# A change to a kernel

A Trainium2 kernel in raw Bass. Each change is traced through the code before it is run; then its result is given, and at the end why.

## The inputs

From the reference program:

~~~python
kernel_name = 'mk_hybrid_d2_jaxref_r8_c39de5'
~~~

The reference program's inputs, by name, type and shape:

~~~text
L0_attn_a_x: float32 [1, 2048, 128]
L0_attn_a_qkv_w: float32 [384, 128]
L0_attn_a_qkv_b: float32 [384]
L0_attn_a_out_w: float32 [128, 128]
L0_attn_a_out_b: float32 [128]
L0_attn_b_wq: float32 [128, 128]
L0_attn_b_bq: float32 [128]
L0_attn_b_wk: float32 [32, 128]
L0_attn_b_bk: float32 [32]
L0_attn_b_wv: float32 [32, 128]
L0_attn_b_bv: float32 [32]
L0_attn_b_wo: float32 [128, 128]
L0_attn_b_bo: float32 [128]
L0_ffn_Wq: float32 [128, 512]
L0_ffn_Wk: float32 [128, 512]
L0_ffn_Wv: float32 [128, 512]
L0_ffn_Wqa: float32 [128, 64]
L0_ffn_Wqb: float32 [64, 512]
L0_ffn_Wka: float32 [128, 64]
L0_ffn_Wkb: float32 [64, 512]
L0_ffn_Wg1a: float32 [128, 16]
L0_ffn_Wg1b: float32 [16, 512]
L0_ffn_bg1: float32 [512]
L0_ffn_Wg2a: float32 [128, 16]
L0_ffn_Wg2b: float32 [16, 512]
L0_ffn_bg2: float32 [512]
L0_ffn_We: float32 [128, 4]
L0_ffn_Wga: float32 [128, 64]
L0_ffn_Wgb: float32 [64, 512]
L0_ffn_norm_w: float32 [64]
L0_ffn_Wo: float32 [512, 128]
L1_attn_a_in_proj_w: float32 [128, 512]
L1_attn_a_conv_w: float32 [256, 1, 4]
L1_attn_a_conv_b: float32 [256]
L1_attn_a_x_proj_w: float32 [256, 40]
L1_attn_a_dt_proj_w: float32 [8, 256]
L1_attn_a_dt_proj_b: float32 [256]
L1_attn_a_A_log: float32 [256, 16]
L1_attn_a_Dparam: float32 [256]
L1_attn_a_out_proj_w: float32 [256, 128]
L1_attn_b_p20_decay_log: float32 [64]
L1_attn_b_p20_theta: float32 [64]
L1_attn_b_ctrl_W: float32 [128, 544]
L1_attn_b_ctrl_b: float32 [544]
L1_attn_b_p20c_W: float32 [128, 384]
L1_attn_b_qconv_w: float32 [128, 4]
L1_attn_b_kconv_w: float32 [128, 4]
L1_attn_b_vconv_w: float32 [128, 4]
L1_attn_b_mnorm_scale: float32 [8]
L1_attn_b_vnorm_scale: float32 [128]
L1_attn_b_ramp_logit: float32 [128]
L1_attn_b_out_W: float32 [256, 128]
L1_attn_b_out_b: float32 [128]
L1_ffn_gate_w: float32 [8, 128]
L1_ffn_gate_bias: float32 [8]
L1_ffn_w1: float32 [8, 128, 128]
L1_ffn_w3: float32 [8, 128, 128]
L1_ffn_w2: float32 [8, 128, 128]
L1_ffn_sw1: float32 [256, 128]
L1_ffn_sw3: float32 [256, 128]
L1_ffn_sw2: float32 [128, 256]
~~~

## The kernel

This version passes the check below. Parts that the changes do not touch are left out, as marked.

~~~python
import math
from contextlib import ExitStack
import concourse.bass as bass
from concourse import mybir
F32 = mybir.dt.float32
BF16 = mybir.dt.bfloat16
ALU = mybir.AluOpType
ACT = mybir.ActivationFunctionType
AX = mybir.AxisListType
N = 2048
D = 128
NT = N // 128
# ... lines 13 to 18 left out
    def inc(self):
        self.made += 1
        return self.sem, self.step
class Queue:
    def __init__(self, engine):
        self.engine, self.past = engine, {}
    def wait_ge(self, signal, n):
        if n > 0 and self.past.get(signal, 0) < n:
            self.past[signal] = n
            if n > signal.given:
                self.engine.wait_ge(signal.sem, (n - signal.given) * signal.step)
# ... lines 30 to 38 left out
    def signals(self, names, step=1):
        return [Signal(self, n + self.uid(), step) for n in names.split()]
# ... lines 41 to 55 left out
        for signals in groups:
# ... lines 57 to 65 left out
def blk(b):
    return slice(b * 512, (b + 1) * 512)
def tile(t):
    return slice(t * 128, (t + 1) * 128)
class LayerNorm:
    def __init__(self, g, mem, banks, x_in=(), pool_from=NB, first=0, ready=None, unread=None, space=None):
        sb = lambda n, s: mem.enter_context(g.nc.sbuf_tensor(f"{n}{g.uid()}", s, F32))
        self.g, self.banks, self.x_in, self.pool_from = g, banks, x_in, pool_from
# ... lines 74 to 81 left out
        self.signals = [Signal(g, n + g.uid(), 1, k) for n, k in given.items()]
# ... lines 83 to 106 left out
        queue, engine, scaled = (g.pool, g.nc.gpsimd, self.scaled_on_pool) if on_pool else (g.dve, g.nc.vector, self.scaled)
# ... lines 108 to 154 left out
    def __init__(self, banks, uses, readers, after=None):
        self.banks, self.uses, self.readers, self.after = banks, uses, readers, after
        self.at = {use: i for i, use in enumerate(uses)}
    def bank(self, u, t):
        return self.banks[self.at[u, t] % len(self.banks)]
# ... lines 160 to 185 left out
def attention(g, w, weights_in, x_in=(), beside=None):
    nc, pe, dve, act, pool, sp = g.nc, g.pe, g.dve, g.act, g.pool, g.sp
    with ExitStack() as mem:
        norm = LayerNorm(g, mem, g.ps[4:8], x_in)
        sb = lambda n, s, d=F32: mem.enter_context(nc.sbuf_tensor(f"{n}{g.uid()}", s, d))
# ... lines 191 to 218 left out
        sums_added, sums_spread, outs_spread, halves_added, sums_inverted, normalised, o_projected, x_added = late
        units = [(0, 0)] + [(1, b) for b in range(NB)] + [(0, b) for b in range(1, NB)]
        half_of = lambda x, k: slice(64 * x, 64 * x + k)
# ... lines 222 to 235 left out
        def bank(*use):
            return Eb[at[use] % 3]
        def bank_read(*use):
            i = at[use] - 3
            if i < 0:
                return (bias_made, 1) if i == -3 else (v_copied, NB)
            what, n, x = uses[i]
            return (exped, 2 * n + x + 1) if what == "exp" else (max_copied, n + 1)
# ... lines 244 to 250 left out
        def on_pe():
# ... lines 252 to 269 left out
            def subtract(n, a):
                pe.wait_ge(choice_made, 4)
                pe.wait_ge((high, mid)[a], n + 1)
                nc.tensor.matmul(unit_bank(n)[:, :], minus[:, :], part[:, n, a, :], start=False, stop=True, skip_group_check=True).then_inc(*subtracted.inc())
# ... lines 274 to 290 left out
            def scores(m, x):
# ... lines 292 to 302 left out
                nc.tensor.matmul(Mb[m % 2][:, blk(x)], Q[p % 2][half_of(x, ROWS), tile(t)], K[p % 2][half_of(x, ROWS), blk(b)], start=True, stop=True).then_inc(*scored.inc())
            def scores_T(n, x):
# ... lines 305 to 307 left out
                pe.wait_ge(*bank_read("exp", n, x))
                nc.tensor.matmul(bank("exp", n, x)[:, :], K[p % 2][half_of(x, ROWS + PARTS), tile(t)], Q[p % 2][half_of(x, ROWS + PARTS), blk(j)],
                                 start=True, stop=True).then_inc(*scored_T.inc())
            def turn_max(s):
                pe.wait_ge(max_split, 4 * (s + 1))
                pe.wait_ge(*bank_read("turn", s, 0))
                nc.tensor.matmul(bank("turn", s, 0)[0:8 * PARTS, 0:128], nparts[:, :, :, :].rearrange("p x r t -> p (x r t)"), g.ident_bf[:, :],
                                 start=True, stop=True).then_inc(*max_turned.inc())
            def values(n, c):
                s, t = n // STAGE, n % STAGE
                cols = slice(256 * c, 256 * c + 256)
                pe.wait_ge(v_copied, NB)
                pe.wait_ge(evacuated, s)
                pe.wait_ge(exped, 2 * (n + 2))
                for x in range(2):
                    for k in range(2):
                        group = 32 * (2 * x + k)
                        i = nc.tensor.matmul(PVb[group:group + VD, cols], V[:, t + k, 2 * (s // NB) + x, :], PT[:, (n + k) % RING, x, cols],
                                             start=(t == 0 and c == 0), stop=(t == STAGE - 2), skip_group_check=True)
                i.then_inc(*valued.inc())
# ... lines 328 to 342 left out
            def make_outs(c):
                s, cols = STAGES - 1, slice(256 * c, 256 * c + 256)
                pe.wait_ge(x_added, 2 * (LAST - 1) + c + 1)
# ... lines 346 to 348 left out
            def project(j, c):
# ... lines 350 to 353 left out
                pe.wait_ge(x_added, 2 * (j - 1) + c + 1)
# ... lines 355 to 412 left out
        def on_dve():
# ... lines 414 to 460 left out
            def add_x(j, c):
# ... lines 462 to 464 left out
                nc.vector.tensor_tensor(x, x, g.ps[2 + c][:, 256:512].rearrange("p (t f) -> p t f", t=2), ALU.add).then_inc(*x_added.inc())
# ... lines 466 to 481 left out
        def on_act():
# ... lines 483 to 501 left out
            def fill_keys(i):
                nc.scalar.copy(K[i][:, :], g.ones_col[:, :].broadcast_to([128, N])).then_inc(*cleared.inc())
# ... lines 504 to 625 left out
        def on_sp():
# ... lines 627 to 637 left out
            def load_keys(loaded, p):
                for x in range(2):
                    h, r = 2 * p + x, 64 * x
                    for rows, parts in ((slice(r, r + 24), 3), (slice(r + 24, r + 40), 2), (slice(r + 40, r + 48), 1)):
                        nc.sync.dma_start(K[p % 2][rows, :], ks[0:parts, bass.ts(h, HD), :]).then_inc(*loaded.inc())
# ... lines 643 to 651 left out
            for s in range(STAGES):
                p = s // NB + 1
                send_negmax(s)
                if s == 0:
# ... lines 656 to 660 left out
                    load_queries(load_q[1], 1, slice(0, N))
# ... lines 662 to 664 left out
                if NB < s < STAGES - NB and s % NB in (1, 2):
# ... lines 666 to 668 left out
                    else:
                        load_queries(load_q[p % 2], p, slice(0, N))
# ... lines 671 to 675 left out
        on_dve()
        on_act()
        g.rest(x_added)
        g.close(early, dmas, main, late, norm.signals, beside.signals if beside else ())
FH, DK = 8, 64
NEXP = 4
# ... lines 682 to 688 stand in the diff
ENTRY_USES = (("turned", 0), ("glow", 0), ("low", 0), ("g0", 0), ("g1", 0), ("mask", 0), ("v", 0), ("klow", 0), ("q2", 0), ("same", 0), ("turned", 1),
              ("cum0", 0), ("cum1", 0), ("glow", 1), ("low", 1), ("k1", 0), ("q1", 0), ("g0", 1), ("g1", 1), ("rows", 0), ("gp", 0), ("logit", 1),
              ("tk1", 0), ("tq1", 0), ("tk0", 0), ("tq0", 0))
def gla_ffn(g, w, weights_in, normed=0):
    nc, pe, dve, act, pool = g.nc, g.pe, g.dve, g.act, g.pool
    with ExitStack() as mem:
# ... lines 695 to 702 stand in the diff
        half, half_dense = sb("half_mask", [128, NT, NEXP, 8]), sb("half_dense", [128, 4, 8])
        eh_rows = sb("exp_half_rows", [128, KD // 2])
        falling = sb("falling", [128, 1, NEXP])
        tri_s = sb("same_expert_tri", [128, NT, 128], BF16)
        cum_s = sb("same_expert_cum", [128, NT, 128])
        two = lambda n, s: [sb(f"{n}{i}", s) for i in range(2)]
        gate, sg = two("out_gateT", [128, 4, 128]), sb("gate_sigmoid", [128, 512])
        v_t, vm = two("v_tile", [128, FH, DK]), two("v_experts", [128, FH, NEXP, DK])
        qg, kg = sb("q_decayed", [128, 2, KD]), two("k_decayed", [128, 2, KD])
        qT, kT = two("q_decayedT", [128, 2, 4, 128]), two("k_decayedT", [128, 2, 4, 128])
        eh = two("exp_second_half", [128, 4, ST])
# ... lines 714 to 716 left out
        sA, sB = sb("scores_dense", [128, 2, 4, 128]), sb("scores_expert", [128, 2, 4, 128])
        SS, U = sb("state_middle", [128, 4, ST, DK]), sb("state_end", [128, 4, ST, DK])
        dec = sb("state_decay", [128, 4, ST])
        qm = sb("q_experts", [128, NEXP, 4, 128])
# ... lines 721 to 723 left out
        every_other = lambda ap, r: ap.rearrange("p (c r y) -> p r c y", r=2, y=128)[:, r, :, :]
        bc = lambda ap: ap.unsqueeze(2).broadcast_to([128, FH, DK])
        half_of = lambda x: slice(64 * x, 64 * x + 64)
        up = lambda ap: ap.unsqueeze(2).broadcast_to([128, ap.shape[1], NEXP])
        Abank, Obank, Dbank = g.ps[3:5], g.ps[5:7], g.ps[7]
# ... lines 729 to 735 stand in the diff
        gate_projected, gate_exped, gate_logged, gate_sigmoid, gate_made = s_gate
        s_gates = g.signals("gate_logits abs_made gate_exp gate_log gates_made cums_made exp_cums halves_made halves_exped halves_turned second_kept")
        gate_logits, abs_made, gate_exp, gate_log, gates_made, cums_made, exp_cums, halves_made, halves_exped, halves_turned, second_kept = s_gates
        s_keys = g.signals("v_made v_copied v_masked k_low k_steps k_exped k_made k_decayed q_low q_kept q_expert q_made q_dense")
        v_made, v_copied, v_masked, k_low, k_steps, k_exped, k_made, k_decayed, q_low, q_kept, q_expert, q_made, q_dense = s_keys
        s_turn = g.signals("k1_turned k1T k0_turned k0T q1_turned q1T q0_turned q0T")
        k1_turned, k1T, k0_turned, k0T, q1_turned, q1T, q0_turned, q0T = s_turn
        s_out = g.signals("decay_made decayed scored scores_masked scores_added experts_spread q_masked out_made out_copied kv_made kv_dense state_added")
        decay_made, decayed, scored, scores_masked, scores_added, experts_spread, q_masked, out_made, out_copied, kv_made, kv_dense, state_added = s_out
# ... lines 745 to 751 stand in the diff
        uses = []
        for t in range(NT):
            tile_uses = [(u, t + USES_AHEAD.get(u, 1)) for u in TILE_USES if t + USES_AHEAD.get(u, 1) < NT]
            if t in LATE_MASKS:
                tile_uses = tile_uses[:-1] + [("mask", LATE_MASKS[t]), tile_uses[-1], ("same", LATE_MASKS[t])]
# ... lines 757 to 762 left out
        bank, bank_read = lambda u, t: part(u, t).bank(u, t), lambda u, t: part(u, t).before(u, t)
        norm.banks = [bank("turned", b) for b in range(NB)]
        gate_bank = lambda t: entry.bank("gp", 0) if t == 0 else Dbank
        first_logits = lambda b: logits[:, 0:EARLY, :] if b == 0 else bank("logit", b)[:, 0:4 * NEXP].rearrange("p (t e) -> p t e", e=NEXP)
        unused = next(k for k in range(3) if ring.banks[k] is not bank("rs", NT - 1) and ring.banks[k] is not bank("out", NT - 1))
        def on_pool():
# ... lines 769 to 775 left out
            nc.gpsimd.memset(half[:, :, :, :], 0.0).then_inc(*masks_begun.inc())
            nc.gpsimd.memset(half_dense[:, :, :], 0.0).then_inc(*masks_begun.inc())
            pool.wait_ge(masks_begun, 2)
            nc.gpsimd.tensor_copy(half_dense[:, 3, 0:2], g.half_col[:, :]).then_inc(*masks_begun.inc())
            for e in range(NEXP):
                i = nc.gpsimd.memset(falling[:, :, e:e + 1], float(NEXP - e))
            i.then_inc(*masks_begun.inc())
            pool.wait_ge(norm.scaled, 4)
            nc.gpsimd.memset(selR[:, :, :], 0.0).then_inc(*constants.inc())
            nc.gpsimd.memset(head_ones[:, :, :], 1.0).then_inc(*constants.inc())
            nc.gpsimd.memset(eh[1][:, :, :], 1.0).then_inc(*zeroed.inc())
            pool.wait_ge(constants, 5)
            nc.gpsimd.affine_select(out=selR[:, :, :], in_=selR[:, :, :], compare_op=ALU.not_equal, fill=1.0, base=0,
                                    pattern=[[-1, NEXP], [0, 128]], channel_multiplier=1).then_inc(*constants.inc())
            nc.gpsimd.affine_select(out=head_ones[:, 0, :], in_=head_ones[:, 0, :], compare_op=ALU.is_ge, fill=0.0, base=63,
# ... lines 791 to 800 stand in the diff
                pool.wait_ge(routed, ROUTED_FIRST if t < EARLY else ROUTED)
                pool.wait_ge(kv_dense, t - 1)
                for e in range(NEXP):
                    i = nc.gpsimd.tensor_scalar(vm[q][:, :, e, :], v_t[q][:, :, :], mask[:, t, e:e + 1], 1.0, ALU.mult, ALU.mult)
                i.then_inc(*v_masked.inc())
            def decay_state(t):
                pool.wait_ge(decay_made, t + 1)
                pool.wait_ge(state_added, 3 * t)
                pool.wait_ge(out_made, t)
                nc.gpsimd.tensor_tensor(SS[:, :, :, :].rearrange("p r s e -> p (r s) e"), U[:, :, :, :].rearrange("p r s e -> p (r s) e"),
                                        dec[:, :, :].rearrange("p r s -> p (r s)").unsqueeze(2).broadcast_to([128, 4 * ST, DK]), ALU.mult).then_inc(*decayed.inc())
            def add_scores(t):
                pool.wait_ge(scores_masked, 4 * t + 4)
                nc.gpsimd.tensor_tensor(sA[:, :, :, :], sA[:, :, :, :], sB[:, :, :, :], ALU.add).then_inc(*scores_added.inc())
            def apply_gate(t):
                pool.wait_ge(squared, t + 1)
                pool.wait_ge(gate_made, t + 1)
# ... lines 818 to 820 left out
            pool.wait_ge(zeroed, 2)
# ... lines 822 to 829 left out
        def on_pe():
            def low_gates(b):
                pe.wait_ge(norm.copied, b + 1)
                pe.wait_ge(*bank_read("glow", b))
                nc.tensor.matmul(bank("glow", b)[0:113, :], w["Wa"][:, 128:241], g.xnT[:, blk(b)], start=True, stop=True).then_inc(*gates_low.inc())
            def low_rank(b):
                pe.wait_ge(*bank_read("low", b))
                nc.tensor.matmul(bank("low", b)[:, :], w["Wa"][:, 0:128], g.xnT[:, blk(b)], start=True, stop=True).then_inc(*low_made.inc())
            def route(b):
                if b > 0:
                    pe.wait_ge(*bank_read("logit", b))
# ... lines 841 to 843 left out
            def turn(b):
                pe.wait_ge(*bank_read("turned", b))
                norm.turn(b)
            def turn_mask(r, b):
                pe.wait_ge(routed, ROUTED_FIRST if b == 0 else ROUTED)
                pe.wait_ge(*r.before("mask", b))
                for c in range(4):
                    i = nc.tensor.transpose(r.bank("mask", b)[0:NEXP, tile(c)], mask[:, 4 * b + c, :], g.ident[:, :])
# ... lines 852 to 858 left out
            def gate_project(t):
                if t == 0:
                    pe.wait_ge(*entry.before("gp", 0))
                else:
                    pe.wait_ge(q_masked, t)
# ... lines 864 to 867 left out
            def gate_logit(t, k):
                u, r = f"g{k}", 64 + 32 * k
                pe.wait_ge(gates_copied, t // 4 + 1)
                pe.wait_ge(*bank_read(u, t))
                nc.tensor.matmul(bank(u, t)[:, :], a2T[r:r + 17, tile(t)], w["Wc"][r:r + 17, :], start=True, stop=True).then_inc(*gate_logits.inc())
            def values(t):
                pe.wait_ge(*bank_read("v", t))
                nc.tensor.matmul(bank("v", t)[:, :], g.xnT[:, tile(t)], w["Wp"][:, 1024:1536], start=True, stop=True).then_inc(*v_made.inc())
            def low_keys(t):
                pe.wait_ge(*bank_read("klow", t))
                pe.wait_ge(low_copied, t // 4 + 1)
                nc.tensor.matmul(bank("klow", t)[:, :], a1T[64:128, tile(t)], w["Wb"][64:128, :], start=True, stop=True).then_inc(*k_low.inc())
            def cumulate(t):
                pe.wait_ge(gates_made, 2 * t + 2)
                pe.wait_ge(same_masked, t // 4 + 1)
                for k, lhs in ((0, g.cum[:, :]), (1, cum_s[:, t, :])):
                    u = f"cum{k}"
                    pe.wait_ge(*bank_read(u, t))
                    nc.tensor.matmul(bank(u, t)[:, :], lhs, gk[t % 2][:, k, :], start=True, stop=True).then_inc(*cums_made.inc())
            def halves(t):
                pe.wait_ge(*bank_read("rows", t))
                pe.wait_ge(masks_begun, 3)
                for r in range(2):
                    for k, lhs in ((0, half_dense[:, :, :]), (1, half[:, t, :, :])):
                        i = nc.tensor.matmul(bank("rows", t)[64 * r + 32 * k:64 * r + 32 * k + 32, 0:KD // 2], lhs.rearrange("p s x -> p (s x)"),
                                             every_other(gk[t % 2][:, k, :], r), start=True, stop=True)
                i.then_inc(*halves_made.inc())
            def turn_halves(t):
                pe.wait_ge(halves_exped, t + 1)
                pe.wait_ge(second_kept, t)
                pe.wait_ge(q_masked, t)
                pe.wait_ge(gate_made, t + 1 if t else 0)
                for c in range(2):
                    i = nc.tensor.transpose(Dbank[:, 256 + 128 * c:384 + 128 * c], eh_rows[:, tile(c)], g.ident[:, :])
                i.then_inc(*halves_turned.inc())
            def keys(t):
                pe.wait_ge(*bank_read("k1", t))
                nc.tensor.matmul(bank("k1", t)[:, :], g.xnT[:, tile(t)], w["Wp"][:, 512:1024], start=True, stop=True).then_inc(*k_made.inc())
            def low_queries(t):
                pe.wait_ge(*bank_read("q2", t))
                nc.tensor.matmul(bank("q2", t)[:, :], a1T[0:64, tile(t)], w["Wb"][0:64, :], start=True, stop=True).then_inc(*q_low.inc())
            def queries(t):
                pe.wait_ge(*bank_read("q1", t))
                nc.tensor.matmul(bank("q1", t)[:, :], g.xnT[:, tile(t)], w["Wp"][:, 0:512], start=True, stop=True).then_inc(*q_made.inc())
            def turn_heads(u, t, src, k):
                pe.wait_ge(*bank_read(u, t))
# ... lines 914 to 916 left out
            def turn_k1(t):
                pe.wait_ge(k_steps, 7 * t + 7)
                turn_heads("tk1", t, kg[t % 2], 1).then_inc(*k1_turned.inc())
            def turn_k0(t):
                pe.wait_ge(k_decayed, t + 1)
                turn_heads("tk0", t, kg[t % 2], 0).then_inc(*k0_turned.inc())
            def turn_q1(t):
                pe.wait_ge(q_expert, t + 1)
                turn_heads("tq1", t, qg, 1).then_inc(*q1_turned.inc())
            def turn_q0(t):
                pe.wait_ge(q_dense, t + 1)
                turn_heads("tq0", t, qg, 0).then_inc(*q0_turned.inc())
            def scores(t, k):
# ... lines 930 to 932 left out
                for y in range(4):
                    for x in range(2):
                        if t == 0 and y == 0 and k == 0:
                            pe.wait_ge(*entry.last(3 + x))
                        if k == 0:
                            pe.wait_ge(state_added, 3 * (t - 1) + x + 1)
                        else:
                            pe.wait_ge(scores_masked, 4 * t + x + 1)
                        i = nc.tensor.matmul(Abank[x][:, tile(y)], kT[q][half_of(x), k, y, :], qT[q][half_of(x), k, y, :], start=True, stop=True)
# ... lines 942 to 972 stand in the diff
                for yy in range(2):
# ... lines 974 to 980 stand in the diff
                for h in range(4 * x, 4 * x + 4):
                    i = nc.tensor.matmul(Abank[x][half_of(h % 2), (h // 2 % 2) * 256:(h // 2 % 2) * 256 + 256], kg[t % 2][:, 1, h * DK:(h + 1) * DK], vm[t % 2][:, h, :, :],
# ... lines 983 to 992 stand in the diff
                pe.wait_ge(*bank_read("rs", t))
                nc.tensor.matmul(bank("rs", t)[:, :], head_ones[:, :, :].rearrange("p x e -> p (x e)"), flat(o_q), start=True, stop=True).then_inc(*sums_made.inc())
            def project(t):
                pe.wait_ge(normalised, t + 1)
                pe.wait_ge(*bank_read("out", t))
# ... lines 998 to 1001 left out
            g.keep_busy(Dbank, 9)
# ... lines 1003 to 1009 left out
            values(0)
# ... lines 1011 to 1014 left out
            g.keep_busy(Dbank, 7)
# ... lines 1016 to 1025 left out
            g.keep_busy(Dbank, 6)
            turn_halves(0)
            turn_k1(0)
            turn_q1(0)
            turn_k0(0)
            turn_q0(0)
            for t in range(NT):
                after = t + 1 < NT
                scores(t, 0)
# ... lines 1035 to 1060 stand in the diff
                    g.keep_busy(ring.banks[unused], 5)
                sum_squares(t)
                if not after:
                    g.keep_busy(ring.banks[unused], 8)
# ... lines 1065 to 1073 stand in the diff
                    turn_mask(ring, LATE_MASKS[t])
                project(t)
                if t in LATE_MASKS:
                    same_expert(ring, LATE_MASKS[t])
                if t == LATE_BLOCKS:
                    turn(2)
# ... lines 1080 to 1084 left out
        def on_dve():
# ... lines 1086 to 1091 left out
            def choose_experts(k, r):
# ... lines 1093 to 1103 left out
                nc.vector.tensor_scalar(rws[:, r], rw[:, r], DK ** -0.5, None, ALU.mult).then_inc(*routed.inc())
                nc.vector.tensor_tensor(mask[:, r, :], prob[:, r, :], up(rw[:, r]), ALU.is_equal).then_inc(*routed.inc())
                dve.wait_ge(routed, done + 8)
                dve.wait_ge(masks_begun, 4)
                nc.vector.tensor_tensor(mask[:, r, :], mask[:, r, :], falling[:, :, :].broadcast_to([128, r.stop - r.start, NEXP]), ALU.mult).then_inc(*routed.inc())
# ... lines 1109 to 1113 left out
                dve.wait_ge(masks_begun, 1)
# ... lines 1115 to 1122 left out
            def weigh_gate(t):
                dve.wait_ge(gate_sigmoid, t + 1)
                dve.wait_ge(gated, t - 1)
                nc.vector.scalar_tensor_tensor(flat(gate[t % 2]), gate_bank(t)[:, :], w["norm"], sg[:, :], ALU.mult, ALU.mult).then_inc(*gate_made.inc())
# ... lines 1127 to 1131 left out
            def subtract_max(t):
# ... lines 1133 to 1138 left out
                nc.vector.tensor_tensor(hv(kg[t % 2][:, 1, :]), hv(ps[:, :]), bc(ks1[:, :]), ALU.subtract).then_inc(*k_steps.inc())
            def normalise_keys(t):
                k, at_ = kg[t % 2], 7 * t
# ... lines 1142 to 1151 left out
                dve.wait_ge(exp_cums, 2 * t + 2)
                nc.vector.tensor_tensor(k[:, 1, :], k[:, 1, :], en[:, 1, :], ALU.mult).then_inc(*k_steps.inc())
            def decay_keys(t):
                dve.wait_ge(k_made, t + 1)
                dve.wait_ge(exp_cums, 2 * t + 1)
                dve.wait_ge(kv_dense, t - 1)
                nc.vector.tensor_tensor(kg[t % 2][:, 0, :], bank("k1", t)[:, :], en[:, 0, :], ALU.mult).then_inc(*k_decayed.inc())
            def expert_queries(t):
                dve.wait_ge(q_kept, t + 1)
                dve.wait_ge(exp_cums, 2 * t + 2)
                nc.vector.tensor_tensor(qg[:, 1, :], qg[:, 1, :], eg[:, 1, :], ALU.mult).then_inc(*q_expert.inc())
            def dense_queries(t):
                dve.wait_ge(q_made, t + 1)
                dve.wait_ge(q0_turned, t)
                nc.vector.scalar_tensor_tensor(qg[:, 0, :], bank("q1", t)[:, :], DK ** -0.5, eg[:, 0, :], ALU.mult, ALU.mult).then_inc(*q_dense.inc())
# ... lines 1167 to 1173 left out
            def mask_scores(t, k):
                dst, mt = ((sA, g.tri[:, :]), (sB, tri_s[:, t, :]))[k]
                for x in range(2):
                    dve.wait_ge(scored, 4 * t + 2 * k + x + 1)
                    dve.wait_ge(out_made, t)
                    nc.vector.tensor_tensor(dst[:, x, :, :], Abank[x][:, :].rearrange("p (h t) -> p h t", h=4),
                                            mt.unsqueeze(1).broadcast_to([128, 4, 128]), ALU.mult).then_inc(*scores_masked.inc())
            def mask_queries(t):
                dve.wait_ge(experts_spread, t + 1)
                dve.wait_ge(q1T, t + 1)
                dve.wait_ge(out_made, t)
                nc.vector.tensor_tensor(qm[:, :, :, :], qT[t % 2][:, 1, :, :].unsqueeze(1).broadcast_to([128, NEXP, 4, 128]),
                                        Dbank[:, :].rearrange("p (e t) -> p e t", e=NEXP).unsqueeze(2).broadcast_to([128, NEXP, 4, 128]), ALU.mult).then_inc(*q_masked.inc())
            def add_state(t, x):
                dve.wait_ge(kv_made, 2 * t + x + 1)
                dve.wait_ge(decayed, t + 1)
                nc.vector.tensor_tensor(U[:, 2 * x:2 * x + 2, 1:ST, :], SS[:, 2 * x:2 * x + 2, 1:ST, :],
# ... lines 1191 to 1197 stand in the diff
                nc.vector.tensor_tensor(flat(o_t), flat(o_t), flat(o_q), ALU.mult).then_inc(*normalised.inc())
            def add_x(t):
                dve.wait_ge(projected, t + 1)
                nc.vector.tensor_tensor(g.x_tok[:, t, :], g.x_tok[:, t, :], bank("out", t)[:, 0:128], ALU.add).then_inc(*x_added.inc())
            first, others = slice(0, EARLY), slice(EARLY, NT)
            norm.statistics(0)
# ... lines 1204 to 1222 left out
            dve.wait_ge(zeroed, 2)
            state_decay(0)
            for t in range(NT):
                after = t + 1 < NT
# ... lines 1227 to 1229 left out
                if after:
                    subtract_max(t + 1)
                    normalise_keys(t + 1)
                    expert_queries(t + 1)
                if t + 2 < NT:
                    finish_gates(t + 2)
# ... lines 1236 to 1247 stand in the diff
                    choose_experts(1, others)
                if t == LATE_BLOCKS:
                    highest_logit(2)
                    highest_logit(3)
                if t in LATE_MASKS:
                    mask_same(ring, LATE_MASKS[t])
        def on_act():
# ... lines 1255 to 1264 left out
            def copy_mask(r, b):
                act.wait_ge(mask_turned, b + 1)
                nc.scalar.copy(maskT[:, blk(b)], r.bank("mask", b)[0:NEXP, :]).then_inc(*mask_copied.inc())
            def sigmoid(t):
                act.wait_ge(gate_projected, t + 1)
                act.wait_ge(gate_made, t)
# ... lines 1271 to 1285 left out
            def copy_values(t):
                act.wait_ge(v_made, t + 1)
                act.wait_ge(kv_dense, t - 1)
                nc.scalar.copy(v_t[t % 2][:, :, :].rearrange("p h e -> p (h e)"), bank("v", t)[:, :]).then_inc(*v_copied.inc())
            def keep_queries(t):
# ... lines 1291 to 1293 left out
                nc.scalar.activation(qg[:, 1, :], bank("q2", t)[:, :], ACT.Copy, scale=rws[:, t:t + 1]).then_inc(*q_kept.inc())
            def exp_keys(t):
                act.wait_ge(k_steps, 7 * t + 2)
                nc.scalar.activation(kg[t % 2][:, 1, :], kg[t % 2][:, 1, :], ACT.Exp).then_inc(*k_exped.inc())
            def exp_cumulated(t):
                for k in range(2):
# ... lines 1300 to 1302 left out
                    nc.scalar.activation(en[:, k, :], bank(f"cum{k}", t)[:, :], ACT.Exp, scale=-1 / 16.0).then_inc(*exp_cums.inc())
            def exp_half(t):
                act.wait_ge(halves_made, t + 1)
                act.wait_ge(halves_turned, t)
                nc.scalar.activation(eh_rows[:, :], bank("rows", t)[:, 0:KD // 2], ACT.Exp, scale=1 / 16.0).then_inc(*halves_exped.inc())
            def copy_k1T(t):
                act.wait_ge(k1_turned, t + 1)
                nc.scalar.copy(kT[t % 2][:, 1, :, :].rearrange("p r t -> p (r t)"), bank("tk1", t)[:, :]).then_inc(*k1T.inc())
            def copy_q1T(t):
                act.wait_ge(q1_turned, t + 1)
                nc.scalar.copy(qT[t % 2][:, 1, :, :].rearrange("p r t -> p (r t)"), bank("tq1", t)[:, :]).then_inc(*q1T.inc())
            def copy_k0T(t):
                act.wait_ge(k0_turned, t + 1)
                nc.scalar.copy(kT[t % 2][:, 0, :, :].rearrange("p r t -> p (r t)"), bank("tk0", t)[:, :]).then_inc(*k0T.inc())
            def copy_q0T(t):
                act.wait_ge(q0_turned, t + 1)
                nc.scalar.copy(qT[t % 2][:, 0, :, :].rearrange("p r t -> p (r t)"), bank("tq0", t)[:, :]).then_inc(*q0T.inc())
            def copy_out(t):
                act.wait_ge(out_made, t + 1)
                act.wait_ge(projected, t)
                for x in range(2):
                    nc.scalar.copy(o_t[:, 2 * x:2 * x + 2, :].rearrange("p y t -> p (y t)"), Obank[x][:, 0:256]).then_inc(*out_copied.inc())
# ... lines 1325 to 1328 left out
            def rms(t):
                act.wait_ge(sums_made, t + 1)
                nc.scalar.activation(flat(o_q), bank("rs", t)[:, :], ACT.Ln, bias=g.eps_ln[:, :], scale=1.0 / DK).then_inc(*sums_log.inc())
# ... lines 1332 to 1343 left out
            copy_values(0)
# ... lines 1345 to 1356 left out
            copy_q1T(0)
            copy_k0T(0)
            copy_q0T(0)
            sigmoid(0)
            for t in range(NT):
# ... lines 1362 to 1369 stand in the diff
                    gate_magnitude(t + 2)
                    softplus(t + 2)
                if after:
                    sigmoid(t + 1)
                if t == LATE_ROUTING:
# ... lines 1375 to 1378 left out
                if after:
# ... lines 1380 to 1395 left out
        g.rest(x_added)
        g.close(s_zero, norm.signals, s_front, s_gate, s_gates, s_keys, s_turn, s_out, s_end)
DI, NS, RANK, CONV = 256, 16, 8, 4
FIRST_USES, FRONT_USES = "v0 v1 xr d0 d1 p2 p3".split(), "v1 xr d0 d1".split()
OUT_AT = 7
def mamba(g, w, weights_in):
    nc, pe, dve, act, pool = g.nc, g.pe, g.dve, g.act, g.pool
    with ExitStack() as mem:
        sb = lambda n, s, d=F32: mem.enter_context(nc.sbuf_tensor(f"{n}{g.uid()}", s, d))
        two = lambda n, s: [sb(f"{n}{i}", s) for i in range(2)]
        xi, res = sb("conv_out", [128, 2, N]), sb("silu_res", [128, 2, N])
        dt, dtx = sb("dt", [128, 2, N]), sb("dt_x", [128, 2, N])
        taps, ones = sb("conv_taps", [128, 2, CONV, 128]), sb("ones_square", [128, 128])
        BC, pick, sel = sb("bc_parts", [96, N], BF16), sb("row_pick", [96, 2 * NS], BF16), sb("row_select", [96, 2 * NS, 128], BF16)
# ... lines 1410 to 1419 left out
        s_const = g.signals("constants selected diagonal_made spread_taps taps_made A_exped A_negated zeroed")
        constants, selected, diagonal_made, spread_taps, taps_made, A_exped, A_negated, zeroed = s_const
# ... lines 1422 to 1426 left out
        b_spread, c_spread, decay_made, c_copied, b_times_x, scanned, carried, c_times_state, summed, y_made, y_gated, last_product, last_gated, out_made, x_added = s_loop
# ... lines 1428 to 1438 left out
        bank, before = lambda u, b: part(u, b).bank(u, b), lambda u, b: part(u, b).before(u, b)
        unit_blk = lambda m: blk(m // NS)
        def on_pool():
            nc.gpsimd.memset(ones[:, :], 1.0).then_inc(*zeroed.inc())
            nc.gpsimd.memset(carry[:, :, :], 0.0).then_inc(*zeroed.inc())
# ... lines 1444 to 1496 left out
        def on_pe():
# ... lines 1498 to 1502 left out
            def convolve(b, c, taps_of):
# ... lines 1504 to 1507 left out
                for q in taps_of:
                    first = max(0, CONV - 1 - q - b * 512)
                    at = b * 512 + first - (CONV - 1 - q)
                    i = nc.tensor.matmul(bank(u, b)[:, first:512], taps[:, c, q, :], g.xnT[:, at:at + 512 - first], start=(q == CONV - 1), stop=(q == 0),
                                         skip_group_check=(b == 0))
                if q == 0:
                    i.then_inc(*conv_made.inc())
            def rows(b):
# ... lines 1516 to 1519 left out
                i.then_inc(*rows_made.inc())
# ... lines 1521 to 1542 left out
            def project_out(b):
# ... lines 1544 to 1548 left out
                i.then_inc(*out_made.inc())
            def project_last():
                b = NB - 1
                pe.wait_ge(*before("out", b))
                for c in range(2):
                    pe.wait_ge(last_gated, c + 1)
                    for t in range(4):
                        i = nc.tensor.matmul(bank("out", b)[:, tile(t)], y[b % 2][:, c, tile(t)], w["out_proj"][:, c, :], start=(c == 0 and t == 0), stop=(c == 1),
                                             skip_group_check=True)
                i.then_inc(*out_made.inc())
            pe.wait_ge(weights_in, weights_in.made)
            pe.wait_ge(zeroed, 1)
# ... lines 1561 to 1602 left out
        def on_dve():
# ... lines 1604 to 1640 left out
            def scan(m):
                n = m % NS
                dve.wait_ge(zeroed, 2)
# ... lines 1644 to 1649 left out
            def finish(b, c):
                dve.wait_ge(summed, 2 * NS * (b + 1) - 1 + c)
                dve.wait_ge(out_made, b - 1)
                nc.vector.scalar_tensor_tensor(y[b % 2][:, c, :], xi[:, c, blk(b)], w["Dp"][:, c:c + 1], Yb[c][:, :], ALU.mult, ALU.add).then_inc(*y_made.inc())
            def add_x(b):
                x = g.x_tok[:, 4 * b:4 * b + 4, :]
                dve.wait_ge(out_made, b + 1)
                nc.vector.tensor_tensor(x, x, bank("out", b).rearrange("p (t f) -> p t f", t=4), ALU.add).then_inc(*x_added.inc())
# ... lines 1658 to 1697 left out
        def on_act():
# ... lines 1699 to 1710 left out
            def copy_rows(b):
                act.wait_ge(rows_made, b + 1)
# ... lines 1713 to 1827 left out
def moe(g, w, weights_in, beside=None, store=None, normed=0, ahead=0):
    nc, pe, dve, act, pool = g.nc, g.pe, g.dve, g.act, g.pool
    with ExitStack() as mem:
        sb = lambda n, s, d=F32: mem.enter_context(nc.sbuf_tensor(f"{n}{g.uid()}", s, d))
# ... lines 1832 to 1843 left out
        constants, table_step = s_const = g.signals("constants table_step")
# ... lines 1845 to 1847 left out
        a_made, b_made, gate_spread, silued, hidden_made, hidden_gated, down_made, block_made, x_added = s_run
# ... lines 1849 to 1871 left out
        def on_pe():
# ... lines 1873 to 1882 left out
            def down_project(r):
# ... lines 1884 to 1888 left out
                pe.wait_ge(x_added, block_of[r] if r < ROUTED_FROM else block_of[r] - 1)
# ... lines 1890 to 1944 left out
        def on_dve():
# ... lines 1946 to 1957 left out
            def add_x(r):
# ... lines 1959 to 1961 left out
                nc.vector.tensor_tensor(x, x, Yb(r), ALU.add).then_inc(*x_added.inc())
# ... lines 1963 to 1994 left out
            def split():
                previous()
                dve.wait_ge(constants, EXPERTS + 1)
                nc.vector.tensor_copy(part(0), m1[:, :, :]).then_inc(*gates_split.inc())
                dve.wait_ge(gates_split, 1)
                nc.vector.tensor_tensor(m1[:, :, :], m1[:, :, :], part(0), ALU.subtract).then_inc(*gates_split.inc())
                dve.wait_ge(gates_split, 2)
                nc.vector.tensor_copy(part(1), m1[:, :, :]).then_inc(*gates_split.inc())
                dve.wait_ge(gates_split, 3)
                nc.vector.tensor_tensor(part(2), m1[:, :, :], part(1), ALU.subtract).then_inc(*gates_split.inc())
# ... lines 2005 to 2103 left out
        self.signals = g.signals("angle_step sines_made decays_made")
# ... lines 2105 to 2144 left out
        self.signals = g.signals("column_step")
# ... lines 2146 to 2212 left out
def delta(g, w, tables, decay_start, made, weights_in):
    nc = g.nc
    with ExitStack() as mem:
        sb = lambda n, s, d=F32: mem.enter_context(nc.sbuf_tensor(f"{n}{g.uid()}", s, d))
        bd, selk, constants = made.bd, made.selk, made.constants
# ... lines 2218 to 2225 left out
        KN, KB, QB = [spread_out(flat[:, 0:N + N // HD], HD + 1)], [spread_out(flat[:, 2 * N:3 * N], HD)], [spread_out(pad[:, 0:N], HD)]
# ... lines 2227 to 2232 left out
        S = [sb(f"state{i}", [128, 2, SEG, HD + 1]) for i in range(2)]
# ... lines 2234 to 2239 left out
        sb = lambda n, s: mem.enter_context(g.nc.sbuf_tensor(f"{n}{g.uid()}", s, F32))
        self.bd, self.selk = sb("head_ones", [128, HEADS, HD]), sb("key_select", [128, HD, HEADS, HD])
        self.swap, self.ones = sb("swap", [128, 128]), sb("ones", [128, 128])
        self.constants, = g.signals("constants")
def delta_constants(g, made):
    nc, pool = g.nc, g.pool
    swap, ones, bd, selk, constants = made.swap, made.ones, made.bd, made.selk, made.constants
# ... lines 2247 to 2265 left out
def delta_front(g, w, tables, r, weights_in, constants, swap, ones, npT, bd, selk, k, bv, dec, by_step, ramp, pad, KN, KB, QB):
    nc, pe, dve, act, pool = g.nc, g.pe, g.dve, g.act, g.pool
    with ExitStack() as mem:
        sb = lambda n, s, d=F32: mem.enter_context(nc.sbuf_tensor(f"{n}{g.uid()}", s, d))
        CT, ST, inv = (tables[:, i, :] for i in range(3))
# ... lines 2271 to 2296 left out
        rows = [(ap, home, i) for ap, home in ((keys_by_step, KB), (scaled_by_step, KN), (queries_by_step, QB)) for i in range(HD)]
# ... lines 2298 to 2538 left out
def delta_steps(g, w, selk, by_step, bv, dec, KN, KB, QB, S, ou, npT, ones, gt, base):
    nc, pe, dve, act, pool = g.nc, g.pe, g.dve, g.act, g.pool
    with ExitStack() as mem:
        sb = lambda n, s, d=F32: mem.enter_context(nc.sbuf_tensor(f"{n}{g.uid()}", s, d))
# ... lines 2543 to 2549 left out
        signals = g.signals("cleared start_made spread copied products predicted updates_made state_added decayed queried summed outs_copied base_made base_read gates_made gates_read")
        cleared, start_made, spread, copied, products, predicted, updates_made, state_added, decayed, queried, summed, outs_copied, base_made, base_read, gates_made, gates_read = signals
# ... lines 2552 to 2566 left out
        bank = lambda *use: g.ps[at[use] % 4]
        def bank_read(*use):
            i = at[use] - 4
            if i < 0:
                return copied, 0
            kind, n = uses[i]
            return (copied, copies_of(n)) if kind == "row" else (base_read, n + 1)
# ... lines 2574 to 2704 left out
        signals = g.signals("q_diagonal k_diagonal scale_made chain_made chained corrected summed squared norms_made norms_log norms_exp normalised projected base_weighed base_added gated x_added")
# ... lines 2706 to 2850 left out
def build(nc):
# ... lines 2852 to 2865 left out
    g.ones_row, rows = keep("ones_row", [1, 128]), keep("row_biases_sb", [128, 2 * D])
# ... lines 2867 to 2869 left out
    whole = nc.alloc_psum_tensor("banks", [128, 8 * 512], F32)
# ... lines 2871 to 2875 left out
    constants, cum_made, row_zeroed = g.signals("constants cum_made row_zeroed")
# ... lines 2877 to 2923 left out
    with ExitStack() as mem:
        tables = mem.enter_context(nc.sbuf_tensor("rotation_tables", [128, 3, N], F32))
# ... lines 2926 to 2933 left out
    def store(b):
        rows = out[0].rearrange("(t p) d -> p t d", p=128)
# ... lines 2936 to 2939 left out
def kernel(**a):
# ... lines 2941 to 2946 left out
    rows = [b[256:384], a["L0_attn_a_out_b"]]
# ... lines 2948 to 2987 left out
~~~

## The check

Each version is built for the chip and then run in the instruction-level simulator with its race detector on. The run must end, and the outputs must be finite and agree with the reference within bounds. A version can fail by a data race, a semaphore race, a deadlock, NaN or inf, wrong values, a read of memory that it has not written, or a refusal by the build. The simulator fills memory that was never written with NaN and refuses most reads of bytes that still belong to an earlier tile.

## Change 1, to the kernel above

~~~diff
--- before.py
+++ after.py
@@ -682,7 +682,7 @@
 KD = FH * DK
 ST = 1 + NEXP
 EARLY, ROUTED_FIRST, ROUTED = 4, 13, 30
-TILE_USES = "cum0 cum1 rows v q2 klow g0 g1 k1 q1 rs tk0 tq0 tk1 tq1 out".split()
+TILE_USES = "cum0 cum1 v rows q2 klow g0 g1 kvd k1 q1 rs tk0 tq0 tk1 tq1 out".split()
 USES_AHEAD = dict(rs=0, out=0, g0=2, g1=2)
 LATE_BLOCKS, LATE_ROUTING = 0, 1
 LATE_MASKS = {2: 1, 3: 2, 4: 3}
@@ -695,8 +695,8 @@
         sb = lambda n, s, d=F32: mem.enter_context(nc.sbuf_tensor(f"{n}{g.uid()}", s, d))
         a1T, a2T = sb("low_rank_qk", [128, N]), sb("low_rank_gates", [128, N])
         ones_at, maskT = sb("bias_rows", [128, 1]), sb("expert_maskT", [NEXP, N])
-        maskR = sb("expert_mask_rows", [NEXP, N], BF16)
-        selR = sb("expert_select", [NEXP, NEXP, 128], BF16)
+        maskR = sb("expert_mask_rows", [128, N], BF16)
+        selR = sb("expert_select", [128, NEXP, 128], BF16)
         head_ones = sb("head_ones", [128, 2, DK])
         mask, prob = sb("expert_mask", [128, NT, NEXP]), sb("expert_prob", [128, NT, NEXP])
         rw, rws, et = sb("expert_weight", [128, NT]), sb("expert_weight_scaled", [128, NT]), sb("expert_tmp", [128, NT])
@@ -729,7 +729,7 @@
         logits = Dbank[:, 0:EARLY * NEXP].rearrange("p (t e) -> p t e", e=NEXP)
         turned_halves = Dbank[:, 256:512].rearrange("p (r s x) -> p r s x", r=4, x=8)[:, :, 8 - ST:8, :]
         norm = LayerNorm(g, mem, None, first=normed)
-        zeroed, constants, masks_begun = s_zero = g.signals("states_zeroed constants masks_begun")
+        zeroed, constants, masks_begun, rows_begun = s_zero = g.signals("states_zeroed constants masks_begun rows_begun")
         s_front = g.signals("low_made low_copied gates_low gates_copied logits_made routed logits_exped mask_turned mask_copied same_made same_masked rows_made")
         low_made, low_copied, gates_low, gates_copied, logits_made, routed, logits_exped, mask_turned, mask_copied, same_made, same_masked, rows_made = s_front
         s_gate = g.signals("gate_projected gate_exped gate_logged gate_sigmoid gate_made")
@@ -745,7 +745,7 @@
         s_end = g.signals("squared gated sums_made sums_log rms_made normalised projected x_added")
         squared, gated, sums_made, sums_log, rms_made, normalised, projected, x_added = s_end
         readers = dict(g0=(gates_made, 2, 1), g1=(gates_made, 2, 2), v=(v_copied, 1, 1), klow=(k_steps, 7, 2), rs=(sums_log, 1, 1), gp=(gate_made, 1, 1),
-                       cum0=(exp_cums, 2, 1), cum1=(exp_cums, 2, 2), rows=(halves_exped, 1, 1), out=(x_added, 1, 1), k1=(k_decayed, 1, 1),
+                       cum0=(exp_cums, 2, 1), cum1=(exp_cums, 2, 2), rows=(halves_exped, 1, 1), out=(x_added, 1, 1), kvd=(state_added, 3, 0), k1=(k_decayed, 1, 1),
                        q2=(q_kept, 1, 1), tk1=(k1T, 1, 1), q1=(q_dense, 1, 1), tk0=(k0T, 1, 1), tq1=(q1T, 1, 1), tq0=(q0T, 1, 1),
                        turned=(norm.copied, 1, 1), low=(low_copied, 1, 1), glow=(gates_copied, 1, 1), mask=(mask_copied, 1, 1), same=(same_masked, 1, 1),
                        logit=(routed, 2, ROUTED_FIRST))
@@ -791,10 +791,12 @@
                                     pattern=[[0, DK]], channel_multiplier=-1).then_inc(*constants.inc())
             nc.gpsimd.affine_select(out=head_ones[:, 1, :], in_=head_ones[:, 1, :], compare_op=ALU.is_ge, fill=0.0, base=-64,
                                     pattern=[[0, DK]], channel_multiplier=1).then_inc(*constants.inc())
+            nc.gpsimd.memset(maskR[:, :], 0.0).then_inc(*rows_begun.inc())
             nc.gpsimd.memset(U[:, :, :, :], 0.0).then_inc(*zeroed.inc())
             def mask_rows(b):
                 pool.wait_ge(mask_copied, b + 1)
-                nc.gpsimd.tensor_copy(maskR[:, blk(b)], maskT[:, blk(b)]).then_inc(*rows_made.inc())
+                pool.wait_ge(rows_begun, 1)
+                nc.gpsimd.tensor_copy(maskR[0:NEXP, blk(b)], maskT[:, blk(b)]).then_inc(*rows_made.inc())
             def mask_values(t):
                 q = t % 2
                 pool.wait_ge(v_copied, t + 1)
@@ -942,31 +944,28 @@
                         if y == 3:
                             i.then_inc(*scored.inc())
             def spread_experts(t):
-                pe.wait_ge(state_added, 3 * t)
                 pe.wait_ge(second_kept, t + 1)
                 pe.wait_ge(routed, 2)
                 pe.wait_ge(rows_made, t // 4 + 1)
                 for e in range(NEXP):
                     i = nc.tensor.matmul(Dbank[:, tile(e)], selR[:, e, :], maskR[:, tile(t)], start=True, stop=True)
                 i.then_inc(*experts_spread.inc())
-            def inter(t, states):
+            def inter(t):
                 pe.wait_ge(decayed, t + 1)
                 pe.wait_ge(out_copied, 2 * t)
                 if t == 0:
                     pe.wait_ge(*entry.last(5))
                     pe.wait_ge(*entry.last(6))
-                for s in states:
+                for s in range(ST):
                     if s == 1:
                         pe.wait_ge(q_masked, t + 1)
                     for yy in range(2):
                         for p in range(2):
                             for x in range(2):
                                 y = 2 * yy + p
-                                i = nc.tensor.matmul(Obank[x][half_of(p), tile(yy)], SS[half_of(x), y, s, :],
+                                nc.tensor.matmul(Obank[x][half_of(p), tile(yy)], SS[half_of(x), y, s, :],
                                                      qT[t % 2][half_of(x), 0, y, :] if s == 0 else qm[half_of(x), s - 1, y, :], start=(s == 0 and yy == 0),
-                                                     stop=(s == ST - 1 and yy == 1), skip_group_check=True)
-                    if s == ST - 1:
-                        i.then_inc(*out_made.inc())
+                                                     stop=False, skip_group_check=True)
             def intra(t):
                 pe.wait_ge(scores_added, t + 1)
                 pe.wait_ge(v_copied, t + 1)
@@ -974,7 +973,8 @@
                     for x in range(2):
                         for p in range(2):
                             y = 2 * yy + p
-                            nc.tensor.matmul(Obank[x][half_of(p), tile(yy)], v_t[t % 2][:, 2 * y + x, :], sA[:, x, y, :], start=False, stop=False, skip_group_check=True)
+                            i = nc.tensor.matmul(Obank[x][half_of(p), tile(yy)], v_t[t % 2][:, 2 * y + x, :], sA[:, x, y, :], start=False, stop=(yy == 1), skip_group_check=True)
+                i.then_inc(*out_made.inc())
             def update(t, x):
                 pe.wait_ge(scores_masked, 4 * t + 3 + x)
                 pe.wait_ge(v_masked, t + 1)
@@ -983,10 +983,9 @@
                                          start=True, stop=True)
                 i.then_inc(*kv_made.inc())
             def update_dense(t):
-                pe.wait_ge(q_masked, t + 1)
-                pe.wait_ge(gate_made, min(t + 2, NT))
+                pe.wait_ge(*bank_read("kvd", t + 1))
                 for h in range(FH):
-                    i = nc.tensor.matmul(Dbank[half_of(h % 2), (h // 2) * DK:(h // 2 + 1) * DK], kg[t % 2][:, 0, h * DK:(h + 1) * DK], v_t[t % 2][:, h, :], start=True, stop=True)
+                    i = nc.tensor.matmul(bank("kvd", t + 1)[half_of(h % 2), (h // 2) * DK:(h // 2 + 1) * DK], kg[t % 2][:, 0, h * DK:(h + 1) * DK], v_t[t % 2][:, h, :], start=True, stop=True)
                 i.then_inc(*kv_dense.inc())
             def sum_squares(t):
                 pe.wait_ge(squared, t + 1)
@@ -1035,26 +1034,25 @@
                 spread_experts(t)
                 if after:
                     cumulate(t + 1)
+                    values(t + 1)
                     halves(t + 1)
                 scores(t, 1)
                 if after:
-                    values(t + 1)
                     low_keys(t + 1)
                     low_queries(t + 1)
-                inter(t, (0,))
-                if after:
                     gate_project(t + 1)
                 if t + 2 < NT:
                     gate_logit(t + 2, 0)
                     gate_logit(t + 2, 1)
+                inter(t)
                 if not after:
                     pe.wait_ge(*ring.last(unused))
                     g.keep_busy(ring.banks[unused], 15)
                 intra(t)
-                inter(t, (1, 2, 3, 4))
                 if after:
                     update(t, 0)
                     update(t, 1)
+                    update_dense(t)
                     keys(t + 1)
                     queries(t + 1)
                 if not after:
@@ -1065,9 +1063,7 @@
                 if after:
                     turn_k0(t + 1)
                     turn_q0(t + 1)
-                if after:
                     turn_halves(t + 1)
-                    update_dense(t)
                     turn_k1(t + 1)
                     turn_q1(t + 1)
                 if t in LATE_MASKS:
@@ -1191,7 +1187,7 @@
                                         Abank[x][:, :].rearrange("p (r x e) -> p r x e", r=2, x=NEXP), ALU.add).then_inc(*state_added.inc())
             def add_state_dense(t):
                 dve.wait_ge(kv_dense, t + 1)
-                nc.vector.tensor_tensor(U[:, :, 0, :], SS[:, :, 0, :], Dbank[:, 0:256].rearrange("p (r e) -> p r e", r=4), ALU.add).then_inc(*state_added.inc())
+                nc.vector.tensor_tensor(U[:, :, 0, :], SS[:, :, 0, :], bank("kvd", t + 1)[:, 0:256].rearrange("p (r e) -> p r e", r=4), ALU.add).then_inc(*state_added.inc())
             def normalise(t):
                 dve.wait_ge(rms_made, t + 1)
                 dve.wait_ge(gated, t + 1)
@@ -1236,12 +1232,12 @@
                 if after:
                     add_state(t, 0)
                     add_state(t, 1)
+                    add_state_dense(t)
                     decay_keys(t + 1)
                     dense_queries(t + 1)
                     weigh_gate(t + 1)
                 normalise(t)
                 if after:
-                    add_state_dense(t)
                     state_decay(t + 1)
                 add_x(t)
                 if t == LATE_ROUTING:
@@ -1362,8 +1358,8 @@
                 after = t + 1 < NT
                 if after:
                     exp_cumulated(t + 1)
+                    copy_values(t + 1)
                     exp_half(t + 1)
-                    copy_values(t + 1)
                     keep_queries(t + 1)
                     exp_keys(t + 1)
                 if t + 2 < NT:
~~~

### Trace

1. The hunks, in order.
   - `TILE_USES`: `v` moves before `rows`; a new use `kvd` stands after `g1`.
   - `maskR` and `selR` grow from NEXP to 128 partitions.
   - New signal `rows_begun` in `s_zero`.
   - `readers` gains `kvd=(state_added, 3, 0)`.
   - Pool memsets all of `maskR`; `mask_rows` waits for it and writes rows 0:NEXP.
   - `spread_experts` loses its `state_added` wait. `inter` becomes one call with no stop and no increment. `intra` comes last, with the stop and `out_made`.
   - `update_dense` leaves `Dbank` for the `kvd` ring bank and loses its `q_masked` and `gate_made` waits.
   - PE order: `values` before `halves`; `gate_project` and `gate_logit` before `inter`; `update_dense` after `update`.
   - DVE: `add_state_dense` reads the ring bank and moves before `decay_keys`. ACT: `copy_values` comes before `exp_half`.

2. Does the ring order match PE issue order? In iteration t PE writes cum0, cum1, v, rows, klow, q2, g0, g1, kvd, k1, q1, rs, tk0, tq0, tk1, tq1, out. The list has q2 before klow, a swap of neighbours. With the three banks that `for k in range(3)` indicates, q2 follows cum1 and klow follows v, so each waits on an earlier, different bank. `kvd` at t+1 exists only while t+1 < NT, as does the `update_dense(t)` call. The insertion of late blocks is left out.

3. Does the reader count for `kvd` fit? `g0=(gates_made, 2, 1)` belongs to the first of two increments per tile, which gives 2t+1 for label t. So `kvd` with label t+1 gives 3(t+1)+0. State increments per tile are `add_state(t,0)`, `add_state(t,1)` and `add_state_dense(t)`. For t=0 the dense add is the third, and 3*1=3. For t=7 it is 24=3*8. For t=14 it is 45=3*15. The count is exact.

4. Which waits do the new ring neighbours carry, and can they cycle?
   - v(t+1) follows the previous out, reader `x_added` >= t. DVE does `add_x(t-1)` at the end of iteration t-1, so it is available. With late masks v follows `same`, whose `mask_same` also ends the DVE iteration.
   - rows follows cum0: `exp_cums`, made by ACT's first loop step.
   - klow follows v: `v_copied`. ACT now copies values straight after `exp_cumulated`, waiting only `kv_dense` >= t, which `update_dense(t-1)` has provided.
   - g0 follows rows: `halves_exped`. ACT's `exp_half(t+1)` needs `halves(t+1)`, issued before.
   - g1 follows q2: `q_kept`, from `keep_queries(t+1)`, behind `low_queries(t+1)`.
   - kvd follows klow: `k_steps`, from `subtract_max(t+1)`, which DVE performs before `add_state`.
   - k1 follows g0 and q1 follows g1: `gates_made` of t+2, from `finish_gates(t+2)`, also before `add_state`; the logits were issued before `inter`.
   - rs follows kvd: `state_added` >= 3t+3. DVE reaches it after `kv_made` and `kv_dense`, both issued earlier on PE. No printed wait there needs rs.
   - tk0 follows k1 and tq0 follows q1, satisfied by `decay_keys` and `dense_queries`, which precede `normalise`.
   No cycle appears.

5. The first trip: the ring's first three uses are cum0, cum1 and v in place of cum0, cum1 and rows. Entry's last use over seven banks at position 2 is index 23, `tq1`, read by `q1T` >= 1; ACT makes `copy_q1T(0)` before its loop. This closes, subject to the unprinted `before` code.
   The last trip: at t=15 only rs and out remain. Order is tk1, tq1, out(14), rs(15), out(15), so the unused bank is that of out(14), and `ring.last(unused)` is `x_added` 15, given by `add_x(14)`. No change comes from kvd.

6. Is `Dbank` still protected without the state wait?
   - `spread_experts(t)` overwrites it. Turned halves are covered by `second_kept` >= t+1. The gate of tile t was drained before `turn_halves(t)`, which waits `gate_made` >= t+1 for t>0; for t=0 the gate is in an entry bank.
   - Dense products no longer live there, so `state_added` 3t protected nothing left.
   - `gate_project(t+1)` waits `q_masked` >= t+1, after `mask_queries(t)` has read.
   - `turn_halves(t+1)` waits `gate_made` >= t+2, `q_masked` and `second_kept`.
   Any DVE read in `state_decay(t)` is left out, but it comes after `add_state_dense(t-1)` in both versions, so the removed wait never covered it.

7. Does `gate_project(t+1)` before `inter(t)` deadlock? It needs `mask_queries(t)`, which needs `experts_spread` (issued), `q1T` and `out_made` >= t, the previous tile's value. `scores(t,1)` is issued before it, so DVE's `mask_scores(t,1)` also runs. This closes.

8. Obank accumulation. `inter` starts at s==0, yy==0 for each x and p. The Trainium skill's PSUM page says `first_mm` clears bits over the bank and the written quadrants, so yy=1 overwrites on its first write and the rest add. Slices s=1..4 then `intra` add in place; a sum does not depend on that order beyond rounding. The stop covers only yy==1, but so did the former stop, and the stop flag has no hardware effect on that page. Does `i.then_inc(*out_made.inc())` after the intra loops cover all matmuls? `i` is the last one, and matmuls complete in program order by the Trainium skill's TensorE page. Readers of `SS`, `qm` and `sA` guarded by `out_made` are thus all earlier; covering `intra` too is stronger for `sA`.

9. The dense operands: `kg[t%2][:,0]` was awaited by `turn_k0(t)` through `k_decayed`, and `v_t` by `intra` through `v_copied`. Overwriting `v_t` for t+2 waits `kv_dense` >= t+1, and `decay_keys(t+2)` waits the same. `add_state_dense` waits `kv_dense` >= t+1, and SS is complete through `decayed` in the preceding `add_state`. `decay_state(t+1)` writes SS only after `state_added` >= 3t+3, so the moved read stays ordered.

10. Wider spread operands. A matmul over 128 partitions now reads all rows of both. `maskR` is memset over `[:, :]` on all partitions before `rows_begun`, and `mask_rows` waits 1 before overwriting four rows; PE waits `rows_made`. `selR` is memset over its whole extent, and `affine_select` tests p-e not equal 0, leaving zeros for p>=4 and ones at p=e. Zero times zero keeps the result. Is `selR` visible to PE? Its writers are Pool instructions ahead of `mask_rows`. The skill's warning about Q7 cores concerns a later Pool instruction starting before other cores finish; here `pool.wait_ge(rows_begun, 1)` stands on a later Pool memset over all 128 partitions, so every core has done its share of the earlier `affine_select`. PE takes `rows_made` after that. Any direct PE wait on `constants` stands in left-out lines.

11. Space and signals. A [4, N] tile already reserved its bytes on all partitions, so no growth occurs. One semaphore is added; `g.close(s_zero, ...)` covers it. Only Pool waits on `rows_begun`, with one incrementer. The ring bank takes [64-row halves, 256 columns] in fp32, within one 2 KiB bank.

12. Weighing. No printed line yields a fault. The riskiest new access is the DVE read of the `kvd` ring bank against its reuse by rs, closed by reader `state_added` at 3(t+1) and the in-order dense add. The next is the full-height read of `selR` and `maskR`, closed by the full memsets and `rows_begun`. The remaining doubt is the unprinted ring constructor and Pool ordering in the detector. The forecast is a pass.

Verdict before the run: it passes the check (chance of passing: 86 in 100).

### Result

The version passed the check. It also gave the right result on a Trainium2 chip.

## Why change 1 passed

A near version failed with a data race:

~~~text
PsumBankConflict: PSUM bank conflict (core 0): Activation READ(banks) and the earlier PE WRITE(banks) both use PSUM bank 5, partitions 0-31, and nothing orders them: the earlier instruction is PE instruction #4439 and engine Activation is only synchronized with PE instructions through #4424.
Prior Instruction I-11343 :  PE Matmult out=[dt.float32@banks_set+3008:[[4096, 64], [1, 64]]] in=[dt.float32@v_tile0_128_set+384:[[512, 128], [1, 64]], dt.float32@k_decayed0_133_set+384:[[1024, 128], [1, 64]]] start_tensor_calc=True stop_tensor_calc=True tile_size=(128, 64) tile_position=(0, 0) 
[cut]
~~~

From that version to this one:

~~~diff
--- before.py
+++ after.py
@@ -683,5 +683,5 @@
 ST = 1 + NEXP
 EARLY, ROUTED_FIRST, ROUTED = 4, 13, 30
-TILE_USES = "cum0 cum1 v rows q2 klow g0 g1 k1 q1 rs tk0 tq0 tk1 tq1 out".split()
+TILE_USES = "cum0 cum1 v rows q2 klow g0 g1 kvd k1 q1 rs tk0 tq0 tk1 tq1 out".split()
 USES_AHEAD = dict(rs=0, out=0, g0=2, g1=2)
 LATE_BLOCKS, LATE_ROUTING = 0, 1
@@ -746,5 +746,5 @@
         squared, gated, sums_made, sums_log, rms_made, normalised, projected, x_added = s_end
         readers = dict(g0=(gates_made, 2, 1), g1=(gates_made, 2, 2), v=(v_copied, 1, 1), klow=(k_steps, 7, 2), rs=(sums_log, 1, 1), gp=(gate_made, 1, 1),
-                       cum0=(exp_cums, 2, 1), cum1=(exp_cums, 2, 2), rows=(halves_exped, 1, 1), out=(x_added, 1, 1), k1=(k_decayed, 1, 1),
+                       cum0=(exp_cums, 2, 1), cum1=(exp_cums, 2, 2), rows=(halves_exped, 1, 1), out=(x_added, 1, 1), kvd=(state_added, 3, 0), k1=(k_decayed, 1, 1),
                        q2=(q_kept, 1, 1), tk1=(k1T, 1, 1), q1=(q_dense, 1, 1), tk0=(k0T, 1, 1), tq1=(q1T, 1, 1), tq0=(q0T, 1, 1),
                        turned=(norm.copied, 1, 1), low=(low_copied, 1, 1), glow=(gates_copied, 1, 1), mask=(mask_copied, 1, 1), same=(same_masked, 1, 1),
@@ -984,7 +984,7 @@
                 i.then_inc(*kv_made.inc())
             def update_dense(t):
-                pe.wait_ge(state_added, 3 * t)
+                pe.wait_ge(*bank_read("kvd", t + 1))
                 for h in range(FH):
-                    i = nc.tensor.matmul(Obank[0][half_of(h % 2), 256 + (h // 2) * DK:256 + (h // 2 + 1) * DK], kg[t % 2][:, 0, h * DK:(h + 1) * DK], v_t[t % 2][:, h, :], start=True, stop=True)
+                    i = nc.tensor.matmul(bank("kvd", t + 1)[half_of(h % 2), (h // 2) * DK:(h // 2 + 1) * DK], kg[t % 2][:, 0, h * DK:(h + 1) * DK], v_t[t % 2][:, h, :], start=True, stop=True)
                 i.then_inc(*kv_dense.inc())
             def sum_squares(t):
@@ -1188,5 +1188,5 @@
             def add_state_dense(t):
                 dve.wait_ge(kv_dense, t + 1)
-                nc.vector.tensor_tensor(U[:, :, 0, :], SS[:, :, 0, :], Obank[0][:, 256:512].rearrange("p (r e) -> p r e", r=4), ALU.add).then_inc(*state_added.inc())
+                nc.vector.tensor_tensor(U[:, :, 0, :], SS[:, :, 0, :], bank("kvd", t + 1)[:, 0:256].rearrange("p (r e) -> p r e", r=4), ALU.add).then_inc(*state_added.inc())
             def normalise(t):
                 dve.wait_ge(rms_made, t + 1)
~~~

The dense key-value product could most easily have broken the kernel. `update_dense(t)` now runs soon after `intra(t)`, behind the two `update` calls, while ACT's `copy_out(t)` may be reading `Obank[x][:, 0:256]`.

The near version put the product in `Obank[0]`, columns 256 to 511, behind `pe.wait_ge(state_added, 3 * t)`, which says nothing about ACT's `copy_out(t)`. Column 3008 is 5*512+448, bank 5. With `v_tile0` at +384 it is the h=6 product of an even tile. The write is the fifteenth PE instruction after #4424: eight matmuls of `update` and seven of `update_dense` fit, so #4424 is likely the last `intra` matmul, the one carrying `out_made`. The ACT read is likely `copy_out`; the message does not name it. The columns are disjoint, yet the bank and quadrant are shared. The message and the PSUM skill page give the same rule: order engines by bank and quadrant.

Here the product goes to `bank("kvd", t + 1)` after `bank_read("kvd", t + 1)`. `kvd=(state_added, 3, 0)` holds that bank's next user, `rs`, until 3t+3, the dense add. `Obank` is left to `inter` and `intra`; `inter(t)` first waits `out_copied` >= 2*t, both copies of tile t-1. The ring constructor is left out.

The trace in hindsight. The forecast was right. Steps 3, 4 and 9 decided it: the count 3(t+1), the ring neighbours and the dense operands.

Step 4 is false in "waiting only `kv_dense` >= t": `copy_values(t+1)` also waits `v_made` >= t+2, supplied by `values(t+1)`, already issued.

Step 8 is false in "covering `intra` too is stronger for `sA`": before the change `intra(t)` preceded `inter(t, (1, 2, 3, 4))`, whose last matmul carried `out_made`, so `sA` was already covered.

Step 4's neighbours do not hold for t=14, which has no g0 or g1: there kvd follows rows, while rs still follows kvd. Steps 2, 4 and 5 rest on the left-out ring and entry code; the pass settles those doubts for the simulator, and the separate chip run gave the right result.

To carry over. When a matmul output moves into spare columns of a PSUM bank, check its order against every engine using that bank and quadrant, whatever the columns. If it goes to a rotating bank instead, recount the reader signal that frees it.
